# DLRM tower: embedding lookups, pairwise dot products, three-layer MLP

A Trainium2 kernel in raw Bass, and a series of changes to it. Each change is traced through the code, then its result is given.

Each block of 256 samples is two tiles of 128. The gpsimd engine gathers embedding rows by indirect DMA, and the last eight tables are looked up by one-hot matmuls against tables split into a high and a low part. The tensor engine turns rows on their way to `slot_flat`, forms a Gram matrix per sample, transposes it through `post_bank` so that the vector engine can pack the pairs, and runs three dense layers in `mlp_bank`. The scalar engine copies turned tiles, applies the ReLUs and stores the output, while the sync engine loads indices, dense features and tables. Every engine runs its own loop over blocks, staggered by one block, and counted semaphores such as `turn_copied`, `gram_copied`, `post_copied` and `w_lo_made` order the sharing of buffers.

## The inputs

The reference program's inputs, by name, type and shape:

~~~text
r_dense_features: float32 [2048, 128]
ids: int32 [2048, 26]
tbl_0: float32 [1250, 128]
tbl_1: float32 [1000, 128]
tbl_2: float32 [1250, 128]
tbl_3: float32 [1000, 128]
tbl_4: float32 [12500, 128]
tbl_5: float32 [12500, 128]
tbl_6: float32 [12500, 128]
tbl_7: float32 [12500, 128]
tbl_8: float32 [125000, 128]
tbl_9: float32 [12500, 128]
tbl_10: float32 [1250, 128]
tbl_11: float32 [1000, 128]
tbl_12: float32 [12500, 128]
tbl_13: float32 [1250, 128]
tbl_14: float32 [1000, 128]
tbl_15: float32 [12500, 128]
tbl_16: float32 [12500, 128]
tbl_17: float32 [12500, 128]
tbl_18: float32 [1000, 128]
tbl_19: float32 [1000, 128]
tbl_20: float32 [1000, 128]
tbl_21: float32 [1000, 128]
tbl_22: float32 [1000, 128]
tbl_23: float32 [1000, 128]
tbl_24: float32 [1000, 128]
tbl_25: float32 [1000, 128]
W_top1: float32 [607, 512]
b_top1: float32 [512]
W_top2: float32 [512, 256]
b_top2: float32 [256]
W_top3: float32 [256, 1]
~~~

## The kernel

This version passes the check below.

~~~python
from contextlib import ExitStack
import concourse.bass as bass
from concourse import mybir
ALU = mybir.AluOpType
ACT = mybir.ActivationFunctionType
F32 = mybir.dt.float32
F32R = mybir.dt.float32r
I32 = mybir.dt.int32
P = 128
U = 2
BS = U * P
NOH = 8
S = 4
K = P // S
PAD = 32
OH_BUFS = 3
RAWS = 3
TB = 3
BANK = 512
def last_use(n, per_block, buffers):
    if n >= buffers:
        return per_block + n - buffers + 1
    before = [m for m in range(per_block) if m % buffers == n % buffers]
    return before[-1] + 1
def build_dlrm_tower(nc, dense, ids, ids_t, tables, w1, b1, w2, b2, w3, out):
    B, D = dense.shape
    F = len(tables)
    TG = F - NOH
    NB = B // BS
    VOH = tables[TG].shape[0]
    NCH = 8
    CR = VOH // NCH
    NG = TG + 1
    GROUPS = [(g, min(g + 4, NG)) for g in range(0, NG, 4)]
    OGROUPS = [(g, min(g + 2, NOH)) for g in range(0, NOH, 2)]
    NGR, NOG = len(GROUPS), len(OGROUPS)
    TILE_GROUPS = U * NGR
    TURNS = TILE_GROUPS + NOG
    TURN_ORDER = [(0, 0), (0, 1), ("oh", 0)] + [(0, g) for g in range(2, NGR)]
    TURN_ORDER += [("oh", g) for g in range(1, NOG)] + [(1, g) for g in range(NGR)]
    turn_use = {what: n for n, what in enumerate(TURN_ORDER)}
    TURNED_0 = NGR + NOG
    NPAIR = (F + 1) * F // 2
    pair_at = [c * F - c * (c - 1) // 2 for c in range(F + 1)]
    CS = next(c for c in range(F) if NPAIR - pair_at[c] <= P)
    FA, FB = pair_at[CS], NPAIR - pair_at[CS]
    CHUNKS = [(0, FB), (FA, NPAIR), (FB, FA)]
    H1, H2 = w1.shape[1], w2.shape[1]
    N1, N2 = H1 // P, H2 // P
    SETS = BANK // PAD
    GB = K // SETS
    JGROUPS = [(j, min(j + 4, F - CS)) for j in range(0, F - CS, 4)]
    POSTS = len(JGROUPS) + 2
    assert D == P and NB * BS == B and CR * NCH == VOH and CR <= P and CS <= F - CS and FA - FB <= FB
    assert N1 * BS == NCH * D == 2 * H1 == N1 * H2
    assert all(t.shape[0] == VOH for t in tables[TG:])
    with ExitStack() as ctx:
        def sb(name, shape, dt=F32):
            return ctx.enter_context(nc.sbuf_tensor(name, shape, dt))
        def psum(name):
            return ctx.enter_context(nc.psum_tensor(name, [P, BANK], F32))
        def sem(name):
            return ctx.enter_context(nc.semaphore(name))
        ones = sb("ones", [P, P])
        ident = sb("ident", [P, P])
        row_of = sb("row_of", [P, NCH], I32)
        idx = [sb(f"idx{u}", [P, F], I32) for u in range(U)]
        rows = [sb(f"rows{u}", [P, NG, D]) for u in range(U)]
        ids_bc = sb("ids_bc", [P, NOH, BS], I32)
        onehot = [sb(f"onehot{i}", [P, NCH, BS], F32R) for i in range(OH_BUFS)]
        raw = [sb(f"raw{i}", [P, N1 * BS]) for i in range(2)]
        h1 = raw[0][:].rearrange("p (n j) -> p n j", j=BS)
        gram_flat = sb("gram", [P, (F - CS) * P])
        gram = gram_flat[:].rearrange("p (j c i) -> p j c i", c=2, i=U * K)
        tbl_raw = [x[:, 0:NCH * D].rearrange("p (c d) -> p c d", d=D) for x in (raw[0], raw[1], gram_flat)]
        w_dense, w_dense2 = raw[0][:, 0:H1], raw[0][:, H1:2 * H1]
        w_pair_01 = raw[1][0:FB, :].rearrange("p (q n) -> p q n", n=H1)
        w_pair_2 = raw[0][0:FA - FB, 0:H1]
        w2_raw = raw[1][:, 0:N1 * H2].rearrange("p (k n) -> p k n", n=H2)
        tbl_hi = [sb(f"tbl_hi{i}", [P, NCH, D], F32R) for i in range(NOH)]
        tbl_lo = [sb(f"tbl_lo{i}", [P, NCH, D], F32R) for i in range(NOH)]
        slot_flat = sb("slot_flat", [P, U, P * (F + 1) + PAD - F - 1])
        slot_t = slot_flat[:, :, 0:P * (F + 1)].rearrange("d u (j f) -> d u j f", f=F + 1)
        pairs = sb("pairs", [P, S, FA])
        pairs_hi = sb("pairs_hi", [FB, 3, BS], F32R)
        pairs_lo = sb("pairs_lo", [FB, 3, BS], F32R)
        dense_hi = sb("dense_hi", [P, BS], F32R)
        dense_lo = sb("dense_lo", [P, BS], F32R)
        h1_hi = sb("h1_hi", [P, N1, BS], F32R)
        h1_lo = sb("h1_lo", [P, N1, BS], F32R)
        h2 = sb("h2", [P, N2, BS])
        y_row = sb("y_row", [1, BS])
        w_dense_hi = sb("w_dense_hi", [P, H1], F32R)
        w_dense_lo = sb("w_dense_lo", [P, H1], F32R)
        w_pair_hi = sb("w_pair_hi", [FB, 3, H1], F32R)
        w_pair_lo = sb("w_pair_lo", [FB, 3, H1], F32R)
        w2_hi = sb("w2_hi", [P, N1, H2], F32R)
        w2_lo = sb("w2_lo", [P, N1, H2], F32R)
        w3_sb = sb("w3_sb", [P, N2])
        b1_sb = sb("b1_sb", [P, N1])
        b2_sb = sb("b2_sb", [P, N2])
        turn_bank = [psum(f"turn_bank{i}") for i in range(TB)]
        gram_bank = psum("gram_bank")
        post_bank = [psum(f"post_bank{i}") for i in range(2)]
        mlp_bank = [psum(f"mlp_bank{i}") for i in range(2)]
        idx_landed = [sem(f"idx_landed{u}") for u in range(U)]
        dense_landed = [sem(f"dense_landed{u}") for u in range(U)]
        rows_landed = [[sem(f"rows_landed{u}_{g}") for g in range(NGR)] for u in range(U)]
        ids_bc_landed = sem("ids_bc_landed")
        tbl_landed = [sem(f"tbl_landed{i}") for i in range(RAWS)]
        w1_landed = sem("w1_landed")
        w2_landed = sem("w2_landed")
        vectors_landed = sem("vectors_landed")
        out_stored = sem("out_stored")
        ones_made = sem("ones_made")
        consts_made = sem("consts_made")
        pads_made = sem("pads_made")
        w_dense_made = sem("w_dense_made")
        w_hi_made = sem("w_hi_made")
        w_lo_made = sem("w_lo_made")
        hi_made = sem("hi_made")
        lo_made = sem("lo_made")
        onehot_made = sem("onehot_made")
        turned = sem("turned")
        picked = sem("picked")
        turn_copied = sem("turn_copied")
        dense_hi_made = sem("dense_hi_made")
        dense_lo_made = sem("dense_lo_made")
        gram_made = sem("gram_made")
        gram_copied = sem("gram_copied")
        post_made = sem("post_made")
        post_copied = sem("post_copied")
        pairs_hi_made = sem("pairs_hi_made")
        l1_made = sem("l1_made")
        h1_made = sem("h1_made")
        h1_lo_made = sem("h1_lo_made")
        l2_made = sem("l2_made")
        h2_made = sem("h2_made")
        l3_made = sem("l3_made")
        y_made = sem("y_made")
        sp_passed = sem("sp_passed")
        pool_passed = sem("pool_passed")
        pe_passed = sem("pe_passed")
        block = ctx.enter_context(nc.Block())
        def load_table(engine, i):
            src = tables[TG + i].rearrange("(c p) d -> p c d", p=CR)
            engine.dma_start(tbl_raw[i % RAWS][0:CR], src).then_inc(tbl_landed[i % RAWS], 16)
        @block.sync
        def _(sp):
            def load_idx(b, u):
                sp.dma_start(idx[u][:], ids[bass.ds(b * BS + u * P, P), :]).then_inc(idx_landed[u], 16)
            def load_dense(b, u):
                sp.dma_start(rows[u][:, 0, :],
                             dense[bass.ds(b * BS + u * P, P), :]).then_inc(dense_landed[u], 16)
            def load_ids_bc(b):
                src = ids_t[TG:F, bass.ds(b * BS, BS)].partition_broadcast(P)
                sp.dma_start(ids_bc[:], src).then_inc(ids_bc_landed, 16)
            load_idx(0, 0)
            load_ids_bc(0)
            load_dense(0, 0)
            load_idx(0, 1)
            for i in range(2, NOH):
                if i >= RAWS:
                    sp.wait_ge(lo_made, i - RAWS + 1)
                load_table(sp, i)
            load_dense(0, 1)
            sp.dma_start(w3_sb[:], w3).then_inc(vectors_landed, 16)
            sp.dma_start(b1_sb[:], b1).then_inc(vectors_landed, 16)
            sp.dma_start(b2_sb[:], b2).then_inc(vectors_landed, 16)
            with sp.Fori(1, NB) as b:
                for u in range(U):
                    for g in range(NGR):
                        lo, hi = GROUPS[g]
                        sp.wait_ge(rows_landed[u][g], b * 16 * (hi - max(lo, 1)))
                        sp.sem_inc(sp_passed, 1)
                    load_idx(b, u)
                    sp.wait_ge(turned, (b - 1) * TILE_GROUPS + u * NGR + 1)
                    load_dense(b, u)
                    if u == 0:
                        sp.wait_ge(onehot_made, b * NOH)
                        load_ids_bc(b)
        @block.gpsimd
        def _(pool):
            nc.gpsimd.memset(ones[:], 1.0).then_inc(ones_made, 1)
            pool.wait_ge(ones_made, 1)
            nc.gpsimd.affine_select(out=ident[:], in_=ones[:], compare_op=ALU.is_equal, fill=0.0, base=0,
                                    pattern=[[-1, P]], channel_multiplier=1).then_inc(consts_made, 1)
            nc.gpsimd.iota(row_of[:], pattern=[[CR, NCH]], base=0, channel_multiplier=1).then_inc(consts_made, 1)
            def gather(b, first):
                for u in range(U):
                    pool.wait_ge(idx_landed[u], (b + 1) * 16)
                    for g, (lo, hi) in enumerate(GROUPS):
                        if not first:
                            pool.wait_ge(turned, (b - 1) * TILE_GROUPS + u * NGR + g + 1)
                            pool.sem_inc(pool_passed, 1)
                        for slot in range(max(lo, 1), hi):
                            t = slot - 1
                            nc.gpsimd.indirect_dma_start(
                                rows[u][:, slot, :], None, tables[t],
                                bass.IndirectOffsetOnAxis(ap=idx[u][:, t:t + 1], axis=0),
                            ).then_inc(rows_landed[u][g], 16)
            gather(0, True)
            with pool.Fori(1, NB) as b:
                gather(b, False)
        @block.tensor
        def _(pe):
            def turn_tile(b, u, first, groups=range(NGR)):
                for g in groups:
                    lo, hi = GROUPS[g]
                    n = turn_use[u, g]
                    if lo == 0:
                        pe.wait_ge(dense_landed[u], (b + 1) * 16)
                    pe.wait_ge(rows_landed[u][g], (b + 1) * 16 * (hi - max(lo, 1)))
                    if not first or n >= TB:
                        pe.wait_ge(turn_copied, (b - 1) * TURNS + last_use(n, TURNS, TB))
                    for slot in range(lo, hi):
                        j = slot - lo
                        mm = nc.tensor.transpose(turn_bank[n % TB][:, j * P:(j + 1) * P],
                                                 rows[u][:, slot, :], ident[:])
                    mm.then_inc(turned, 1)
            def pick(b, first, groups=range(NOG)):
                for g in groups:
                    lo, hi = OGROUPS[g]
                    n = turn_use["oh", g]
                    if not first or n >= TB:
                        pe.wait_ge(turn_copied, (b - 1) * TURNS + last_use(n, TURNS, TB))
                    for i in range(lo, hi):
                        pe.wait_ge(onehot_made, b * NOH + i + 1)
                        if first:
                            pe.wait_ge(lo_made, i + 1)
                        for c in range(NCH):
                            for part in (tbl_hi, tbl_lo):
                                mm = nc.tensor.matmul(
                                    turn_bank[n % TB][:, (i - lo) * BS:(i - lo + 1) * BS],
                                    part[i][0:CR, c, :], onehot[i % OH_BUFS][0:CR, c, :],
                                    start=(c == 0 and part is tbl_hi), stop=(c == NCH - 1 and part is tbl_lo))
                        mm.then_inc(picked, 1)
            def gram_tile(b, u, first, banks=range(GB)):
                pe.wait_ge(turn_copied, b * TURNS + (TURNS if u else TURNED_0))
                for h in banks:
                    if not first or u or h:
                        pe.wait_ge(gram_copied, (b * U + u) * GB + h)
                    for k in range(SETS):
                        for s in range(S):
                            at = s * K + h * SETS + k
                            mm = nc.tensor.matmul(gram_bank[s * PAD:(s + 1) * PAD, k * PAD:k * PAD + F],
                                                  slot_flat[:, u, at * (F + 1):at * (F + 1) + PAD],
                                                  slot_t[:, u, at, 0:F],
                                                  start=True, stop=True, tile_position=(0, s * PAD))
                    mm.then_inc(gram_made, 1)
            def turn_gram(b, first, groups=range(len(JGROUPS))):
                for n in groups:
                    lo, hi = JGROUPS[n]
                    if n == 0:
                        pe.wait_ge(gram_copied, (b + 1) * U * GB)
                    if not first or n >= 2:
                        pe.wait_ge(post_copied, (b - 1) * POSTS + last_use(n, POSTS, 2))
                        pe.sem_inc(pe_passed, 1)
                    for j in range(lo, hi):
                        mm = nc.tensor.transpose(post_bank[n % 2][:, (j - lo) * P:(j - lo + 1) * P],
                                                 gram_flat[:, j * P:(j + 1) * P], ident[:])
                    mm.then_inc(post_made, 1)
            def turn_pairs(b):
                n = len(JGROUPS)
                pe.wait_ge(post_copied, b * POSTS + n)
                pe.sem_inc(pe_passed, 1)
                for s in range(S):
                    mm = nc.tensor.transpose(post_bank[n % 2][0:FB, s * P:(s + 1) * P],
                                             pairs[:, s, 0:FB], ident[:])
                mm.then_inc(post_made, 1)
                for s in range(S):
                    at = s * U * K
                    mm = nc.tensor.transpose(post_bank[(n + 1) % 2][0:FA - FB, at:at + U * K],
                                             pairs[0:U * K, s, FB:FA], ident[0:U * K, 0:U * K])
                mm.then_inc(post_made, 1)
            def split_product(dst, w_hi, w_lo, x_hi, x_lo, start, stop):
                nc.tensor.matmul(dst, w_hi, x_hi, start=start, stop=False)
                nc.tensor.matmul(dst, w_hi, x_lo, start=False, stop=False)
                return nc.tensor.matmul(dst, w_lo, x_hi, start=False, stop=stop)
            def layer1(b, first):
                if first:
                    pe.wait_ge(w_lo_made, 4)
                    pe.wait_ge(vectors_landed, 3 * 16)
                pe.wait_ge(dense_lo_made, b + 1)
                pe.wait_ge(post_copied, (b + 1) * POSTS)
                for n in range(N1):
                    if not first and n == 0:
                        pe.wait_ge(h2_made, b * N2)
                    if not first and n == 2:
                        pe.wait_ge(y_made, b)
                    dst = mlp_bank[n // 2][:, (n % 2) * BS:(n % 2 + 1) * BS]
                    at = slice(n * P, (n + 1) * P)
                    split_product(dst, w_dense_hi[:, at], w_dense_lo[:, at], dense_hi[:], dense_lo[:], True, False)
                    for q, (lo, hi) in enumerate(CHUNKS):
                        mm = split_product(dst, w_pair_hi[0:hi - lo, q, at], w_pair_lo[0:hi - lo, q, at],
                                           pairs_hi[0:hi - lo, q, :], pairs_lo[0:hi - lo, q, :], False, q == 2)
                    if n % 2:
                        mm.then_inc(l1_made, 1)
            def layer2(b, parts=range(N2)):
                for m in parts:
                    for k in range(N1):
                        if m == 0:
                            pe.wait_ge(h1_lo_made, b * N1 + max(k, 1) + 1)
                        at = slice(m * P, (m + 1) * P)
                        mm = split_product(mlp_bank[0][:, m * BS:(m + 1) * BS], w2_hi[:, k, at], w2_lo[:, k, at],
                                           h1_hi[:, k, :], h1_lo[:, k, :], k == 0, k == N1 - 1)
                if m == N2 - 1:
                    mm.then_inc(l2_made, 1)
            def layer3(b):
                for k in range(N2):
                    pe.wait_ge(h2_made, b * N2 + k + 1)
                    mm = nc.tensor.matmul(mlp_bank[1][0:1, 0:BS], w3_sb[:, k:k + 1], h2[:, k, :],
                                          start=(k == 0), stop=(k == N2 - 1))
                mm.then_inc(l3_made, 1)
            pe.wait_ge(consts_made, 1)
            turn_tile(0, 0, True, range(0, 2))
            pick(0, True, range(0, 1))
            turn_tile(0, 0, True, range(2, NGR))
            pick(0, True, range(1, NOG))
            pe.wait_ge(pads_made, 1)
            gram_tile(0, 0, True)
            turn_tile(0, 1, True)
            gram_tile(0, 1, True, range(0, 1))
            def body(b, second):
                turn_tile(b, 0, False, range(0, 2))
                pick(b, False, range(0, 1))
                gram_tile(b - 1, 1, second, range(1, GB))
                turn_tile(b, 0, False, range(2, NGR))
                turn_gram(b - 1, second, range(0, 2))
                pick(b, False, range(1, 2))
                turn_gram(b - 1, second, range(2, len(JGROUPS)))
                pick(b, False, range(2, NOG))
                turn_pairs(b - 1)
                gram_tile(b, 0, False, range(0, 1))
                layer1(b - 1, second)
                gram_tile(b, 0, False, range(1, GB))
                turn_tile(b, 1, False, range(0, 2))
                layer2(b - 1, range(0, 1))
                turn_tile(b, 1, False, range(2, 3))
                layer2(b - 1, range(1, N2))
                turn_tile(b, 1, False, range(3, NGR))
                layer3(b - 1)
                gram_tile(b, 1, False, range(0, 1))
            body(1, True)
            with pe.Fori(2, NB) as b:
                body(b, False)
            gram_tile(NB - 1, 1, False, range(1, GB))
            turn_gram(NB - 1, False)
            turn_pairs(NB - 1)
            layer1(NB - 1, False)
            layer2(NB - 1)
            layer3(NB - 1)
        @block.scalar
        def _(act):
            def copy_tile(b, u, first, groups=range(NGR)):
                if not first and 0 in groups:
                    act.wait_ge(gram_made, ((b - 1) * U + u + 1) * GB)
                    act.wait_ge(dense_lo_made, b)
                for g in groups:
                    lo, hi = GROUPS[g]
                    n = turn_use[u, g]
                    act.wait_ge(turned, b * TILE_GROUPS + u * NGR + g + 1)
                    src = turn_bank[n % TB][:, 0:(hi - lo) * P].rearrange("d (f j) -> d j f", j=P)
                    nc.scalar.copy(slot_t[:, u, :, lo:hi], src).then_inc(turn_copied, 1)
            def copy_picked(b, first, groups):
                if not first and 0 in groups:
                    act.wait_ge(gram_made, b * U * GB)
                for g in groups:
                    lo, hi = OGROUPS[g]
                    n = turn_use["oh", g]
                    act.wait_ge(picked, b * NOH + hi)
                    dst = slot_t[:, :, :, NG + lo:NG + hi]
                    src = turn_bank[n % TB][:, 0:(hi - lo) * BS].rearrange("d (f u j) -> d u j f", u=U, j=P)
                    nc.scalar.copy(dst, src).then_inc(turn_copied, 1)
            def copy_dense(b, first):
                act.wait_ge(turn_copied, b * TURNS + turn_use[1, 0] + 1)
                if not first:
                    act.wait_ge(l1_made, b * (N1 // 2))
                src = slot_t[:, :, :, 0].rearrange("d u (s k) -> d s u k", s=S)
                dst = dense_hi[:].rearrange("d (s u k) -> d s u k", s=S, u=U)
                nc.scalar.copy(dst, src).then_inc(dense_hi_made, 1)
            def relu1(b):
                for n in range(N1):
                    if n % 2 == 0:
                        act.wait_ge(l1_made, b * (N1 // 2) + n // 2 + 1)
                    src = mlp_bank[n // 2][:, (n % 2) * BS:(n % 2 + 1) * BS]
                    nc.scalar.activation(h1[:, n, :], src, ACT.Relu, bias=b1_sb[:, n:n + 1])
                    nc.scalar.activation(h1_hi[:, n, :], src, ACT.Relu, bias=b1_sb[:, n:n + 1]).then_inc(h1_made, 1)
            def relu2(b):
                act.wait_ge(l2_made, b + 1)
                for m in range(N2):
                    nc.scalar.activation(h2[:, m, :], mlp_bank[0][:, m * BS:(m + 1) * BS],
                                         ACT.Relu, bias=b2_sb[:, m:m + 1]).then_inc(h2_made, 1)
            def store_y(b, first):
                act.wait_ge(l3_made, b + 1)
                if not first:
                    act.wait_ge(out_stored, b * 16)
                src = mlp_bank[1][0:1, 0:BS].rearrange("o (s u k) -> o s u k", s=S, u=U)
                dst = y_row[:].rearrange("o (u s k) -> o s u k", s=S, u=U)
                nc.scalar.copy(dst, src).then_inc(y_made, 1)
                act.wait_ge(y_made, b + 1)
                act.dma_start(out[bass.ds(b * BS, BS), :].rearrange("j o -> o j"), y_row[:]).then_inc(out_stored, 16)
            load_table(act, 0)
            load_table(act, 1)
            def split_table(i):
                act.wait_ge(tbl_landed[i % RAWS], (i // RAWS + 1) * 16)
                nc.scalar.copy(tbl_hi[i][0:CR], tbl_raw[i % RAWS][0:CR]).then_inc(hi_made, 1)
            split_table(0)
            split_table(1)
            split_table(2)
            copy_tile(0, 0, True, range(0, 2))
            split_table(3)
            copy_picked(0, True, range(0, 1))
            split_table(4)
            for g in range(2, NGR):
                copy_tile(0, 0, True, range(g, g + 1))
                if g + 3 < NOH:
                    split_table(g + 3)
            for i in range(NGR + 3, NOH):
                split_table(i)
            copy_picked(0, True, range(1, NOG - 1))
            act.wait_ge(lo_made, NOH)
            act.dma_start(w_dense, w1[0:D, :]).then_inc(w1_landed, 16)
            act.dma_start(w_dense2, w1[D + NPAIR:2 * D + NPAIR, :]).then_inc(w1_landed, 16)
            for q, (lo, hi) in enumerate(CHUNKS[0:2]):
                act.dma_start(w_pair_01[:, q, :], w1[D + lo:D + hi, :]).then_inc(w1_landed, 16)
            copy_picked(0, True, range(NOG - 1, NOG))
            copy_tile(0, 1, True, range(0, 2))
            act.wait_ge(w_dense_made, 1)
            nc.scalar.copy(w_dense_hi[:], w_dense).then_inc(w_hi_made, 1)
            nc.scalar.copy(w_pair_hi[:, 0:2, :], w_pair_01).then_inc(w_hi_made, 1)
            act.wait_ge(w_lo_made, 1)
            act.dma_start(w_pair_2, w1[D + CHUNKS[2][0]:D + CHUNKS[2][1], :]).then_inc(w1_landed, 16)
            act.wait_ge(w_lo_made, 2)
            act.dma_start(w2_raw, w2.rearrange("(k p) n -> p k n", p=P)).then_inc(w2_landed, 16)
            copy_tile(0, 1, True, range(2, NGR))
            copy_dense(0, True)
            act.wait_ge(w1_landed, 5 * 16)
            nc.scalar.copy(w_pair_hi[0:FA - FB, 2, :], w_pair_2).then_inc(w_hi_made, 1)
            act.wait_ge(w2_landed, 16)
            nc.scalar.copy(w2_hi[:], w2_raw).then_inc(w_hi_made, 1)
            def body(b, second):
                copy_tile(b, 0, False, range(0, 2))
                copy_picked(b, False, range(0, 1))
                copy_tile(b, 0, False, range(2, NGR))
                copy_picked(b, False, range(1, NOG))
                relu1(b - 1)
                copy_tile(b, 1, False, range(0, 3))
                relu2(b - 1)
                copy_tile(b, 1, False, range(3, NGR))
                store_y(b - 1, second)
                copy_dense(b, False)
            act.wait_ge(w_lo_made, 3)
            body(1, True)
            with act.Fori(2, NB) as b:
                body(b, False)
            relu1(NB - 1)
            relu2(NB - 1)
            store_y(NB - 1, False)
            act.wait_ge(out_stored, NB * 16)
        @block.vector
        def _(dve):
            def make_onehot(b, i, first):
                if i == 0:
                    dve.wait_ge(ids_bc_landed, (b + 1) * 16)
                if not first or i >= OH_BUFS:
                    dve.wait_ge(picked, (b - 1) * NOH + last_use(i, NOH, OH_BUFS))
                nc.vector.tensor_tensor(
                    onehot[i % OH_BUFS][0:CR], ids_bc[0:CR, i:i + 1, :].to_broadcast([CR, NCH, BS]),
                    row_of[0:CR, :].unsqueeze(2).to_broadcast([CR, NCH, BS]), ALU.is_equal,
                ).then_inc(onehot_made, 1)
            def copy_gram(b, u, h):
                dve.wait_ge(gram_made, (b * U + u) * GB + h + 1)
                src = gram_bank[:].rearrange("p (k c) -> p c k", c=PAD)
                at = slice(u * K + h * SETS, u * K + (h + 1) * SETS)
                nc.vector.tensor_copy(gram[:, 0:CS, 0, at], src[:, 0:CS, :])
                nc.vector.tensor_copy(gram[:, :, 1, at], src[:, CS:F, :]).then_inc(gram_copied, 1)
            def pack_pairs(b, groups=range(len(JGROUPS))):
                for n in groups:
                    lo, hi = JGROUPS[n]
                    dve.wait_ge(post_made, b * POSTS + n + 1)
                    for j in range(lo, hi):
                        for part, c in enumerate((j, CS + j)):
                            if part == 0 and c >= CS:
                                continue
                            at = slice(part * U * K, (part + 1) * U * K)
                            src = post_bank[n % 2][at, (j - lo) * P:(j - lo + 1) * P]
                            src = src.rearrange("p (s a) -> p s a", a=PAD)[:, :, c + 1:F + 1]
                            dst = pairs[at, :, pair_at[c] - part * FA:pair_at[c + 1] - part * FA]
                            cp = nc.vector.tensor_copy(dst, src)
                    cp.then_inc(post_copied, 1)
            def split_pairs(b):
                for i in range(2):
                    n = len(JGROUPS) + i
                    dve.wait_ge(post_made, b * POSTS + n + 1)
                    if i == 0:
                        src = post_bank[n % 2][0:FB, :].rearrange("p (s c j) -> p c s j", s=S, c=2)
                        hi, lo = (x[:, 0:2, :].rearrange("p c (s j) -> p c s j", s=S)
                                  for x in (pairs_hi, pairs_lo))
                    else:
                        src = post_bank[n % 2][0:FA - FB, 0:BS]
                        hi, lo = (x[0:FA - FB, 2, :] for x in (pairs_hi, pairs_lo))
                    nc.vector.tensor_copy(hi, src).then_inc(pairs_hi_made, 1)
                    dve.wait_ge(pairs_hi_made, b * 2 + i + 1)
                    nc.vector.tensor_tensor(lo, src, hi.bitcast(F32), ALU.subtract).then_inc(post_copied, 1)
            def split_dense(b):
                dve.wait_ge(dense_hi_made, b + 1)
                nc.vector.tensor_tensor(
                    dense_lo[:].rearrange("d (s u k) -> d s u k", s=S, u=U),
                    slot_t[:, :, :, 0].rearrange("d u (s k) -> d s u k", s=S),
                    dense_hi[:].bitcast(F32).rearrange("d (s u k) -> d s u k", s=S, u=U),
                    ALU.subtract).then_inc(dense_lo_made, 1)
            def split_h1(b):
                for n in range(N1):
                    dve.wait_ge(h1_made, b * N1 + n + 1)
                    nc.vector.tensor_tensor(h1_lo[:, n, :], h1[:, n, :], h1_hi[:, n, :].bitcast(F32),
                                            ALU.subtract).then_inc(h1_lo_made, 1)
            nc.vector.memset(slot_flat[:, :, P * (F + 1):], 0.0).then_inc(pads_made, 1)
            nc.vector.memset(gram[:, CS:, 0, :], 0.0)
            dve.wait_ge(consts_made, 2)
            for i in range(NOH):
                dve.wait_ge(hi_made, i + 1)
                nc.vector.tensor_tensor(tbl_lo[i][0:CR], tbl_raw[i % RAWS][0:CR],
                                        tbl_hi[i][0:CR].bitcast(F32), ALU.subtract).then_inc(lo_made, 1)
                make_onehot(0, i, True)
            def split_weight(i, lo, hi, whole):
                dve.wait_ge(w_hi_made, i + 1)
                nc.vector.tensor_tensor(lo, whole, hi.bitcast(F32), ALU.subtract).then_inc(w_lo_made, 1)
            copy_gram(0, 0, 0)
            dve.wait_ge(w1_landed, 4 * 16)
            nc.vector.tensor_tensor(w_dense, w_dense, w_dense2, ALU.add).then_inc(w_dense_made, 1)
            copy_gram(0, 0, 1)
            split_weight(0, w_dense_lo[:], w_dense_hi[:], w_dense)
            split_weight(1, w_pair_lo[:, 0:2, :], w_pair_hi[:, 0:2, :], w_pair_01)
            for i in range(OH_BUFS):
                make_onehot(1, i, False)
            split_dense(0)
            copy_gram(0, 1, 0)
            split_weight(2, w_pair_lo[0:FA - FB, 2, :], w_pair_hi[0:FA - FB, 2, :], w_pair_2)
            split_weight(3, w2_lo[:], w2_hi[:], w2_raw)
            def steps(b, last):
                make_onehot(b, OH_BUFS, False)
                make_onehot(b, OH_BUFS + 1, False)
                copy_gram(b - 1, 1, 1)
                pack_pairs(b - 1, range(0, 2))
                for i in range(OH_BUFS + 2, NOH):
                    make_onehot(b, i, False)
                pack_pairs(b - 1, range(2, len(JGROUPS)))
                split_pairs(b - 1)
                copy_gram(b, 0, 0)
                split_h1(b - 1)
                copy_gram(b, 0, 1)
                if not last:
                    for i in range(OH_BUFS):
                        make_onehot(b + 1, i, False)
                split_dense(b)
                copy_gram(b, 1, 0)
            with dve.Fori(1, NB - 1) as b:
                steps(b, False)
            steps(NB - 1, True)
            copy_gram(NB - 1, 1, 1)
            pack_pairs(NB - 1)
            split_pairs(NB - 1)
            split_h1(NB - 1)
def kernel(**inputs):
    import numpy as _np
    import concourse.bacc as _bacc
    from concourse import mybir as _mybir
    from concourse.bass_utils import run_bass_kernel_spmd as _run
    nc = _bacc.Bacc("TRN2", target_bir_lowering=False, num_devices=1)
    arrays = {}
    def given(name, array):
        a = _np.ascontiguousarray(array)
        arrays[f"in_{name}_dram"] = a
        return nc.dram_tensor(f"in_{name}_dram", a.shape, _mybir.dt.from_np(a.dtype), kind="ExternalInput").ap()
    dense = given("r_dense_features", inputs["r_dense_features"])
    ids = given("ids", inputs["ids"])
    ids_t = given("ids_t", _np.asarray(inputs["ids"]).T)
    tables = [given(f"tbl_{t}", inputs[f"tbl_{t}"]) for t in range(inputs["ids"].shape[1])]
    w1, w2 = given("W_top1", inputs["W_top1"]), given("W_top2", inputs["W_top2"])
    b1, b2, w3 = (given(n, _np.asarray(inputs[n]).reshape(-1, 128).T) for n in ("b_top1", "b_top2", "W_top3"))
    out = nc.dram_tensor("out_0_dram", (dense.shape[0], 1), _mybir.dt.float32, kind="ExternalOutput").ap()
    build_dlrm_tower(nc, dense, ids, ids_t, tables, w1, b1, w2, b2, w3, out)
    r = _run(nc, [arrays], core_ids=[0])
    return r.results[0]["out_0_dram"]
~~~

## The check

Each version is built for the chip and then run in the instruction-level simulator with its race detector on. The run must end, and the outputs must be finite and agree with the reference within bounds. A version can fail by a data race (a PSUM bank conflict among them), a semaphore race, a deadlock, NaN or inf, wrong values, a read of memory that it has not written, or a refusal by the build. The simulator fills memory that was never written with NaN and refuses most reads of bytes that still belong to an earlier tile.

## Change 1, to the kernel above

~~~diff
--- before.py
+++ after.py
@@ -89,7 +89,8 @@
         h1_hi = sb("h1_hi", [P, N1, BS], F32R)
         h1_lo = sb("h1_lo", [P, N1, BS], F32R)
         h2 = sb("h2", [P, N2, BS])
-        y_row = sb("y_row", [1, BS])
+        y_cols = sb("y_cols", [P, NB * U])
+        y_rows = sb("y_rows", [NB * U, P])
         w_dense_hi = sb("w_dense_hi", [P, H1], F32R)
         w_dense_lo = sb("w_dense_lo", [P, H1], F32R)
         w_pair_hi = sb("w_pair_hi", [FB, 3, H1], F32R)
@@ -138,6 +139,8 @@
         h2_made = sem("h2_made")
         l3_made = sem("l3_made")
         y_made = sem("y_made")
+        y_turned = sem("y_turned")
+        y_rows_made = sem("y_rows_made")
         sp_passed = sem("sp_passed")
         pool_passed = sem("pool_passed")
         pe_passed = sem("pe_passed")
@@ -307,10 +310,12 @@
                 if m == N2 - 1:
                     mm.then_inc(l2_made, 1)
             def layer3(b):
-                for k in range(N2):
-                    pe.wait_ge(h2_made, b * N2 + k + 1)
-                    mm = nc.tensor.matmul(mlp_bank[1][0:1, 0:BS], w3_sb[:, k:k + 1], h2[:, k, :],
-                                          start=(k == 0), stop=(k == N2 - 1))
+                for u in range(U):
+                    for k in range(N2):
+                        if u == 0:
+                            pe.wait_ge(h2_made, b * N2 + k + 1)
+                        mm = nc.tensor.matmul(mlp_bank[1][:, u:u + 1], h2[:, k, u * P:(u + 1) * P],
+                                              w3_sb[:, k:k + 1], start=(k == 0), stop=(k == N2 - 1))
                 mm.then_inc(l3_made, 1)
             pe.wait_ge(consts_made, 1)
             turn_tile(0, 0, True, range(0, 2))
@@ -350,6 +355,8 @@
             layer1(NB - 1, False)
             layer2(NB - 1)
             layer3(NB - 1)
+            pe.wait_ge(y_made, NB)
+            nc.tensor.transpose(mlp_bank[0][0:NB * U, 0:P], y_cols[:], ident[:]).then_inc(y_turned, 1)
         @block.scalar
         def _(act):
             def copy_tile(b, u, first, groups=range(NGR)):
@@ -389,17 +396,12 @@
             def relu2(b):
                 act.wait_ge(l2_made, b + 1)
                 for m in range(N2):
-                    nc.scalar.activation(h2[:, m, :], mlp_bank[0][:, m * BS:(m + 1) * BS],
-                                         ACT.Relu, bias=b2_sb[:, m:m + 1]).then_inc(h2_made, 1)
-            def store_y(b, first):
+                    src = mlp_bank[0][:, m * BS:(m + 1) * BS].rearrange("p (s u k) -> p s u k", s=S, u=U)
+                    dst = h2[:, m, :].rearrange("p (u s k) -> p s u k", s=S, u=U)
+                    nc.scalar.activation(dst, src, ACT.Relu, bias=b2_sb[:, m:m + 1]).then_inc(h2_made, 1)
+            def copy_y(b):
                 act.wait_ge(l3_made, b + 1)
-                if not first:
-                    act.wait_ge(out_stored, b * 16)
-                src = mlp_bank[1][0:1, 0:BS].rearrange("o (s u k) -> o s u k", s=S, u=U)
-                dst = y_row[:].rearrange("o (u s k) -> o s u k", s=S, u=U)
-                nc.scalar.copy(dst, src).then_inc(y_made, 1)
-                act.wait_ge(y_made, b + 1)
-                act.dma_start(out[bass.ds(b * BS, BS), :].rearrange("j o -> o j"), y_row[:]).then_inc(out_stored, 16)
+                nc.scalar.copy(y_cols[:, bass.ds(b * U, U)], mlp_bank[1][:, 0:U]).then_inc(y_made, 1)
             load_table(act, 0)
             load_table(act, 1)
             def split_table(i):
@@ -448,7 +450,7 @@
                 copy_tile(b, 1, False, range(0, 3))
                 relu2(b - 1)
                 copy_tile(b, 1, False, range(3, NGR))
-                store_y(b - 1, second)
+                copy_y(b - 1)
                 copy_dense(b, False)
             act.wait_ge(w_lo_made, 3)
             body(1, True)
@@ -456,8 +458,12 @@
                 body(b, False)
             relu1(NB - 1)
             relu2(NB - 1)
-            store_y(NB - 1, False)
-            act.wait_ge(out_stored, NB * 16)
+            copy_y(NB - 1)
+            act.wait_ge(y_turned, 1)
+            nc.scalar.copy(y_rows[:], mlp_bank[0][0:NB * U, 0:P]).then_inc(y_rows_made, 1)
+            act.wait_ge(y_rows_made, 1)
+            act.dma_start(out.rearrange("(n j) o -> n (j o)", j=P), y_rows[:]).then_inc(out_stored, 16)
+            act.wait_ge(out_stored, 16)
         @block.vector
         def _(dve):
             def make_onehot(b, i, first):
~~~

The change makes `layer3` produce one output column per tile, gathers all blocks in `y_cols`, and transposes and stores them once at the end. Two things are to be checked: whether the sample order that `relu2` writes into `h2` reaches the matching rows of `out`, and whether the last transpose into `mlp_bank[0]` runs after every `y_cols` column is written and `relu2` has read that bank.

`split_pairs` and `copy_dense` order the layer columns by s, u, k. `relu2` reads `mlp_bank[0]` as `p (s u k) -> p s u k` and writes `h2` through `p (u s k) -> p s u k`, so column u * 128 + s * 32 + k is sample s * 32 + k of tile u. `layer3` contracts `h2[:, k, u * P:(u + 1) * P]` into column u, whose partition j is sample j. `copy_y(b)` places it in column 2b + u of `y_cols`; transposed, it is row 2b + u, stored at (2b + u) * 128 + j. The start at u = 1 clears bits of the shared bank, but the Trainium skill's page "PSUM — Partial Sum Buffer" says data stays, and the u = 0 sum is already complete.

`y_made` rises once per block, and `pe.wait_ge(y_made, NB)` precedes the last transpose, so all NB * U columns are written. The last `copy_y` waits for `l3_made`, which follows `h2_made` at NB * N2, so `relu2` has finished reading bank 0. `y_turned`, `y_rows_made` and `out_stored` then order the copy, the store and the end.

Verdict: it passes the check.

Result: the version passed the check.

## Change 2, to the kernel above

~~~diff
--- before.py
+++ after.py
@@ -516,7 +516,6 @@
                     nc.vector.tensor_tensor(h1_lo[:, n, :], h1[:, n, :], h1_hi[:, n, :].bitcast(F32),
                                             ALU.subtract).then_inc(h1_lo_made, 1)
             nc.vector.memset(slot_flat[:, :, P * (F + 1):], 0.0).then_inc(pads_made, 1)
-            nc.vector.memset(gram[:, CS:, 0, :], 0.0)
             dve.wait_ge(consts_made, 2)
             for i in range(NOH):
                 dve.wait_ge(hi_made, i + 1)
~~~

The change removes the vector engine's initial memset of `gram[:, CS:, 0, :]`. Two things are to be checked: whether every element of `gram_flat` that `turn_gram` transposes is written beforehand or harmless to the elements beside it, and whether `pack_pairs` takes from `post_bank` only elements that come from values written by `copy_gram`.

`copy_gram` writes `gram[:, 0:CS, 0, at]` and `gram[:, :, 1, at]`. Its four calls per block cover 4 × 16 = 64 values of the last dimension, and `turn_gram` waits for `gram_copied` at `(b + 1) * U * GB`, which is four per block. Only the half c = 0 with j at or above CS is left out, and it may hold NaN, with which the simulator fills memory never written; what counts is where the NaN goes. In a transpose of `gram_flat`, output row m depends on column m alone. The unwritten columns are the first 64 of their slice: NaN reaches output partitions 0 to 63 there, and partitions 64 to 127 come from the written half.

`pack_pairs` reads partitions 0 to 63 for part 0 with c = j, and `if part == 0 and c >= CS:` skips exactly the slices whose first half was never written. Part 1 reads partitions 64 to 127, always from c = 1. Later transposes into `post_bank` replace old contents, as they must already do for stale finite values. The removed memset carried no increment, so no wait loses its source.

Verdict: it passes the check.

Result: the version passed the check.

## Change 3, to the kernel above

~~~diff
--- before.py
+++ after.py
@@ -527,15 +527,16 @@
                 dve.wait_ge(w_hi_made, i + 1)
                 nc.vector.tensor_tensor(lo, whole, hi.bitcast(F32), ALU.subtract).then_inc(w_lo_made, 1)
             copy_gram(0, 0, 0)
-            dve.wait_ge(w1_landed, 4 * 16)
+            make_onehot(1, 0, False)
+            copy_gram(0, 0, 1)
+            for i in range(1, OH_BUFS):
+                make_onehot(1, i, False)
+            split_dense(0)
+            dve.wait_ge(w1_landed, 5 * 16)
             nc.vector.tensor_tensor(w_dense, w_dense, w_dense2, ALU.add).then_inc(w_dense_made, 1)
-            copy_gram(0, 0, 1)
+            copy_gram(0, 1, 0)
             split_weight(0, w_dense_lo[:], w_dense_hi[:], w_dense)
             split_weight(1, w_pair_lo[:, 0:2, :], w_pair_hi[:, 0:2, :], w_pair_01)
-            for i in range(OH_BUFS):
-                make_onehot(1, i, False)
-            split_dense(0)
-            copy_gram(0, 1, 0)
             split_weight(2, w_pair_lo[0:FA - FB, 2, :], w_pair_hi[0:FA - FB, 2, :], w_pair_2)
             split_weight(3, w2_lo[:], w2_hi[:], w2_raw)
             def steps(b, last):
~~~

The change reorders the vector engine's first-block work, moving one-hot, gram and `split_dense` steps ahead of the weight addition, and raises its `w1_landed` wait to `5 * 16`. Two things are to be checked: whether all five counted loads are issued without needing `w_dense_made` first, and whether the scalar engine can signal `dense_hi_made` for `split_dense(0)` before `w_dense_made` is signalled.

The scalar engine issues `w_dense`, `w_dense2` and two `w_pair_01` loads before `act.wait_ge(w_dense_made, 1)`, bringing `w1_landed` to 64. The fifth load, `w_pair_2`, stands after `act.wait_ge(w_lo_made, 1)`. That increment comes from `split_weight(0)`, behind the addition that signals `w_dense_made`. The new wait for 80 ahead of that addition therefore can never be met. It is a second fault, because the vector engine stops earlier in its program.

`split_dense(0)` now precedes the `w1_landed` wait, and it waits for `dense_hi_made` at 1. Only `copy_dense(0, True)` gives that, and the scalar program places it after `act.wait_ge(w_dense_made, 1)`. The scalar engine gets that far: it has copied groups 0 and 1 of tile 1, whose transposes need, of the Gram copies, only `gram_copied` at 1 from `copy_gram(0, 0, 0)`.

The vector engine also reaches `split_dense(0)`, since block 0's picks and the first two Gram banks are complete and the sync engine has loaded block 1's `ids_bc`. It then holds `dense_hi_made` at 0 against 1, while the scalar engine holds `w_dense_made` at 0 against 1. Each needs an increment that lies behind the other's wait, and neither moves.

Verdict: it deadlocks.

Result: the version deadlocked.

~~~text
DeadlockException: Deadlock detected!
simulate(): machine quiescent with 15 timeline(s) still parked — deadlock:
  Core 0: ACT waits for DVE, DVE waits for ACT.
  The program has branches, so an instruction said to be still to come may never run.
  Core 0: ACT is stuck at I-2341 (TensorCopy, kernel.py:430): w_dense_made (Sem125) is 0 and must be >= 1. DVE I-2602 (TensorTensor, kern
~~~
